# A change to a kernel

A Trainium2 kernel in raw Bass. Each change is traced through the code before it is run; then its result is given, and at the end why.

## The inputs

From the reference program:

~~~python
kernel_name = 'mk_metaformer_d1_conv_nchw256_42d1e8'
~~~

The reference program's inputs, by name, type and shape:

~~~text
x: float32 [4, 256, 64, 64]
L0_conv_wq: float32 [64, 256]
L0_conv_bq: float32 [64]
L0_conv_wk: float32 [64, 256]
L0_conv_bk: float32 [64]
L0_conv_wv: float32 [256, 256]
L0_conv_bv: float32 [256]
L0_ffn_attention_mask: float32 [8, 1, 1, 4096]
L0_ffn_wr: float32 [256, 1]
L0_ffn_br: float32 [1]
L0_ffn_w1: float32 [256, 1024]
L0_ffn_b1: float32 [1024]
L0_ffn_w2: float32 [1024, 256]
L0_ffn_b2: float32 [256]
~~~

## The kernel

This version passes the check below. Parts that the changes do not touch are left out, as marked.

~~~python
from contextlib import ExitStack
import concourse.bass as bass
from concourse import mybir
F32 = mybir.dt.float32
F16 = mybir.dt.float16
I32 = mybir.dt.int32
U32 = mybir.dt.uint32
ALU = mybir.AluOpType
ACT = mybir.ActivationFunctionType
AX = mybir.AxisListType
P = 128
B = 4
N = 4096
C = 256
D = 64
HID = 1024
CC = C // P
HC = HID // P
NT = N // P
KEEP = N // 2
QB = 256
QT = QB // P
NB = N // QB
BLOCKS = B * NB
AHEAD = NB + 1
STEPS = NT // 2
UNITS = QT * (N // 512)
VW = 514
VLO = 258
ROWS = B * KEEP
FB = 256
FT = FB // P
NF = ROWS // FB
RING = 4
NI = NF // RING
SHIFT = 6.0
UNIT_OF = [1, 2, 1, 1, 1, 2, 1, 1, 2, 1, 1, 1, 1, 0, 0, 0]
assert sum(UNIT_OF) == UNITS and len(UNIT_OF) == STEPS
BIG = 100000.0
def build(nc, x, wq, wk, wv, bq, bk, bv, wr, br, w1, b1, w2, b2, out):
    ctx = ExitStack()
    with ctx:
        def sb(name, shape, dt):
            return ctx.enter_context(nc.sbuf_tensor(name, shape, dt))
        def sem(name):
            return ctx.enter_context(nc.semaphore(name))
        packed = nc.dram_tensor("packed", (ROWS, 2), F32, kind="Internal").ap()
        ln_rows = nc.dram_tensor("ln_rows", (B * N, C), F32, kind="Internal").ap()
        x_v = x.rearrange("(k t p) c -> k p t c", p=P, t=QT)
# ... lines 50 to 55 left out
        wq_s = sb("wq_s", [P, 2, CC, P], F16)
        wk_s = sb("wk_s", [P, 2, CC, P], F16)
        wv_s = sb("wv_s", [P, 2, CC, C], F16)
        w1_s = sb("w1_s", [P, 2, CC, HID], F16)
        w2_s = sb("w2_s", [P, 2, HC, C], F16)
        bq_s = sb("bq_s", [P, 1], F32)
        bk_s = sb("bk_s", [P, 1], F32)
        br_s = sb("br_s", [P, 1], F32)
        b1_s = sb("b1_s", [P, HC], F32)
        bv_s = sb("bv_s", [P, QT, C], F32)
        wr_s = sb("wr_s", [P, C], F32)
        b2_s = sb("b2_s", [P, FT, C], F32)
        ka = [sb(f"ka{i}", [P, N], F16) for i in range(2)]
        kb = [sb(f"kb{i}", [P, N], F16) for i in range(2)]
        qa = [sb(f"qa{i}", [P, N], F16) for i in range(2)]
        qb = [sb(f"qb{i}", [P, N], F16) for i in range(2)]
        vs = [sb(f"vs{i}", [P, NT, VW], F16) for i in range(2)]
        xp = sb("xp", [P, QT, C], F32)
        xr = sb("xr", [P, QT, C], F32)
        y32 = sb("y32", [P, QT, C], F32)
        yhl = sb("yhl", [P, 2, QT, C], F16)
        yt = sb("yt", [P, 2, CC, QB], F16)
        st = sb("st", [P, QT, 6], F32)
        mv = sb("mv", [P, QT, 2], F32)
        ve = sb("ve", [P, QT], F32)
        rstd = sb("rstd", [P, QT], F32)
        mhalf = sb("mhalf", [P, QT], F32)
        p32 = sb("p32", [P, 2, 2, QB], F32)
# ... lines 84 to 90 left out
        tb = sb("tb", [P, QT, C], F32)
# ... lines 92 to 96 left out
        wjunk = sb("wjunk", [P, QT, C], F32)
        lnb = sb("lnb", [P, QT, C], F32)
        res = sb("res", [P, QT, C], F32)
# ... lines 100 to 137 left out
        h32, hhi, hlo = p32, phi, plo
        yb = tb
        zb = sb("zb", [P, 2, FT, C], F32)
        stage = vs[1][:, :, :].rearrange("p a b -> p (a b)").bitcast(F32)
        sizes = [CC * P, CC * P, CC * C, CC * HID, HC * C]
        starts = [sum(sizes[:i]) for i in range(len(sizes))]
        staged = [stage[:, a:a + n] for a, n in zip(starts, sizes)]
        split = [w[:, :, :, :].rearrange("p h a b -> p h (a b)") for w in (wq_s, wk_s, wv_s, w1_s, w2_s)]
        bank = [ctx.enter_context(nc.psum_tensor(f"bank{i}", [P, 512], F32)) for i in range(8)]
        s_bank = [bank[0], bank[1]]
        m_bank = [bank[2], bank[3]]
        o_bank = [bank[4], bank[5]]
        r_bank = bank[6]
        p_bank = bank[7]
        h_bank = [bank[0], bank[1]]
        y_bank = [bank[2], bank[3]]
        x_bank = bank[4]
        def f16(b):
            return b[:, :].bitcast(F16)
        weights_in = sem("weights_in")
        xp_in = sem("xp_in")
        xr_in = sem("xr_in")
        consts = sem("consts")
        waits_settled = sem("waits_settled")
        consts_dve = sem("consts_dve")
        w_hi = sem("w_hi")
        w_lo = sem("w_lo")
        var_ready = sem("var_ready")
        dve_p = sem("dve_p")
        rstd_ready = sem("rstd_ready")
        y_ready = sem("y_ready")
        yhi_ready = sem("yhi_ready")
        ylo_ready = sem("ylo_ready")
        t_done = sem("t_done")
        yt_ready = sem("yt_ready")
        kq_done = sem("kq_done")
        kqhi_ready = sem("kqhi_ready")
        kqlo_ready = sem("kqlo_ready")
        v_done = sem("v_done")
        vhi_ready = sem("vhi_ready")
        vlo_ready = sem("vlo_ready")
# ... lines 179 to 218 left out
        E_N = 9
        P_N = 2 * QT
        own_order = [0]
        ROUTE_PARTS = 11
        ROUTE_AT = {0: 0, 2: 1, 4: 2, 6: 3, 8: 4, 10: 5}
        RC_N = 10
        WEIGHTS = 14 * 16
        CONSTS_DVE = 10
        def settled(eng):
            eng.sem_inc(waits_settled, 1)
        block = ctx.enter_context(nc.Block())
        @block.sync
        def _(sp):
            for k, w in enumerate((wq, wk, wv, w1, w2)):
                sp.dma_start(staged[k], w).then_inc(weights_in, 16)
            for s, w in ((bq_s, bq), (bk_s, bk), (br_s, br), (b1_s, b1), (wr_s, wr)):
                sp.dma_start(s[:, :], w).then_inc(weights_in, 16)
            for s, w in ((bv_s, bv), (b2_s, b2)):
                for i in range(2):
                    sp.dma_start(s[:, i, :], w).then_inc(weights_in, 16)
            def of_block(view, k):
                return view[bass.ds(k, 1)].rearrange("k p t c -> p (k t) c")
            def load_projected(h):
                sp.wait_ge(y_ready, h * QT + QT)
                sp.dma_start(xp[:, :, :], of_block(x_v, h)).then_inc(xp_in, 16)
            def load_residual(k):
                sp.wait_ge(dve_e, k * E_N + 3)
                sp.dma_start(xr[:, :, :], of_block(x_v, k)).then_inc(xr_in, 16)
            def store_ln(k):
                sp.wait_ge(ln_ready, k * QT + QT)
                sp.dma_start(of_block(ln_v, k), lnb[:, :, :]).then_inc(ln_out, 16)
            def store_sum(k):
                sp.wait_ge(res_ready, k + 2)
                sp.dma_start(of_block(out_v, k), res[:, :, :]).then_inc(res_out, 16)
            with sp.Fori(0, AHEAD + 1) as h:
                load_projected(h)
            load_residual(0)
            load_projected(AHEAD + 1)
            with sp.Fori(1, BLOCKS - AHEAD - 1) as k:
                load_residual(k)
                load_projected(k + AHEAD + 1)
                store_ln(k - 1)
                store_sum(k - 1)
            with sp.Fori(BLOCKS - AHEAD - 1, BLOCKS) as k:
                load_residual(k)
                store_ln(k - 1)
                store_sum(k - 1)
            store_ln(BLOCKS - 1)
            store_sum(BLOCKS - 1)
            sp.wait_ge(pack_out, (B - 1) * NT * 16)
            def load_ids(f, ring):
                sp.dma_start(idw[:, ring, :, :],
                             packed_v[bass.ds(f, 1)].rearrange("f p t c -> p (f t) c")).then_inc(id_in[ring], 16)
            def load_ids_of(i):
                for ring in range(RING):
                    sp.wait_ge(z_out[ring], i * (FT * 16))
                    load_ids(i * RING + ring, ring)
            for ring in range(RING):
                load_ids(ring, ring)
            with sp.Fori(1, NI - NI // B) as i:
                load_ids_of(i)
            sp.wait_ge(pack_out, B * NT * 16)
            with sp.Fori(NI - NI // B, NI) as i:
                load_ids_of(i)
            sp.wait_ge(ln_out, BLOCKS * 16 + 16)
            sp.wait_ge(res_out, BLOCKS * 16 + 16)
            for ring in range(RING):
                sp.wait_ge(z_out[ring], NI * FT * 16)
        @block.gpsimd
        def _(pool):
            G = nc.gpsimd
# ... lines 290 to 292 left out
            G.iota(cand_i[:, :], pattern=[[1, 15]], base=1, channel_multiplier=0).then_inc(consts, 1)
            pool.wait_ge(consts, 4)
            G.affine_select(out=ident[:, :], in_=ident[:, :], compare_op=ALU.not_equal, fill=1.0,
                            base=0, pattern=[[-1, P]], channel_multiplier=1).then_inc(consts, 1)
            G.affine_select(out=tri16[:, :], in_=tri16[:, :], compare_op=ALU.is_ge, fill=1.0,
                            base=0, pattern=[[-1, P]], channel_multiplier=1).then_inc(consts, 1)
            def project_rstd(h):
                pool.wait_ge(var_ready, h + 1)
                G.tensor_tensor(rstd[:, :], ve[:, :], mhalf[:, :], ALU.pow).then_inc(rstd_ready, 1)
            def project_lo(h):
                pool.wait_ge(yhi_ready, h + 1)
                pool.wait_ge(t_done, h + 1)
                G.tensor_tensor(yhl[:, 1, :, :], y32[:, :, :], yhl[:, 0, :, :], ALU.subtract).then_inc(ylo_ready, 1)
            def end_rstd(k):
                pool.wait_ge(evar_ready, k + 1)
                G.tensor_tensor(erstd[:, :], eve[:, :], mhalf[:, :], ALU.pow).then_inc(erstd_ready, 1)
            def residual(k):
                pool.wait_ge(xr_in, k * 16 + 16)
                G.tensor_tensor(xr[:, :, :], xr[:, :, :], bv_s[:, :, :], ALU.add).then_inc(xr_ready, 1)
            def end_sum(k):
                pool.wait_ge(ln_ready, k * QT + QT)
                pool.wait_ge(res_out, k * 16 + 16)
                G.tensor_tensor(res[:, :, :], tb[:, :, :], lnb[:, :, :], ALU.add).then_inc(res_ready, 1)
            def pack(tiles):
                for t in tiles:
                    G.indirect_dma_start(
                        out=packed, out_offset=bass.IndirectOffsetOnAxis(ap=rowi[:, t:t + 1].bitcast(U32), axis=0),
                        in_=pk[:, t, :], in_offset=None, bounds_check=ROWS - 1, oob_is_err=False,
                    ).then_inc(pack_out, 16)
            def attend(k, first, projects):
                if projects:
                    project_rstd(k + AHEAD)
                if not first:
                    end_rstd(k - 1)
                residual(k)
                if projects:
                    project_lo(k + AHEAD)
                if not first:
                    end_sum(k - 1)
            pool.wait_ge(weights_in, WEIGHTS)
            pool.wait_ge(consts_dve, CONSTS_DVE)
            project_rstd(0)
            project_lo(0)
            with pool.Fori(1, AHEAD) as h:
                project_rstd(h)
                project_lo(h)
            attend(0, True, True)
            with pool.Fori(1, NB) as k:
                attend(k, False, True)
            for b in range(1, B):
                for nb in range(3):
                    attend(b * NB + nb, False, b < B - 1)
                pool.wait_ge(rows_ready, b)
                for nb in range(3, 11):
                    pack(range((nb - 3) * 4, (nb - 2) * 4))
                    attend(b * NB + nb, False, b < B - 1)
                pool.wait_ge(pack_out, b * NT * 16)
                with pool.Fori(11, NB - 1) as nb:
                    attend(b * NB + nb, False, b < B - 1)
# ... lines 352 to 354 left out
            def gather(f, i, ring):
                pool.wait_ge(id_in[ring], i * 16 + 16)
                if not (isinstance(f, int) and f < 2):
                    pool.wait_ge(tlo_ready, f - 1)
                    settled(pool)
                for t in range(FT):
# ... lines 361 to 365 left out
            def scatter(f, ring):
                pool.wait_ge(z_ready, f * FT + FT)
                settled(pool)
                for t in range(FT):
# ... lines 370 to 373 left out
                    ).then_inc(z_out[ring], 16)
            pool.wait_ge(ln_out, BLOCKS * 16 + 16)
            pool.wait_ge(res_out, BLOCKS * 16 + 16)
            def mlp(i, packs, last):
                for ring in range(RING):
# ... lines 379 to 385 left out
            mlp(0, None, False)
            pool.wait_ge(rows_ready, B)
            for i in range(1, 5):
                mlp(i, (i - 1) * 8, False)
# ... lines 390 to 392 left out
        @block.scalar
        def _(act):
            A = nc.scalar
            act.wait_ge(weights_in, WEIGHTS)
            for s, w in zip(staged, split):
                A.copy(w[:, 0, :], s).then_inc(w_hi, 1)
            def y_hi(h):
                act.wait_ge(y_ready, h * QT + QT + 2)
                act.wait_ge(t_done, h + 1)
                A.copy(yhl[:, 0, :, :], y32[:, :, :]).then_inc(yhi_ready, 1)
            def y_t(h):
                act.wait_ge(t_done, h + 2)
                A.copy(yt[:, :, :, :].rearrange("p h c n -> p (h c n)"), f16(p_bank)).then_inc(yt_ready, 1)
            def kq_hi(h, par, nb):
                cols = bass.ds(nb * QB, QB)
                act.wait_ge(kq_done, h + 1)
                A.activation(ka[par][:, cols], p_bank[:, 0:QB], ACT.Identity, bias=bk_s[:, 0:1])
                A.activation(qb[par][:, cols], p_bank[:, QB:2 * QB], ACT.Identity, bias=bq_s[:, 0:1])
                A.activation(qa[par][0:D, cols], p_bank[0:D, QB:2 * QB], ACT.Identity, bias=bq_s[0:D, 0:1]
                             ).then_inc(kqhi_ready, 1)
            def v_hi(h, par, nb):
                act.wait_ge(v_done, h + 1)
                A.copy(vs[par][:, bass.ds(nb * QT, QT), 0:C], p_bank[:, :].rearrange("p (t c) -> p t c", t=QT)
                       ).then_inc(vhi_ready, 1)
            def exponent(t, j):
                act.wait_ge(s_done, t + 1)
                act.wait_ge(lo_done, t + 1)
                A.activation(p32[:, j % 2, :, :].rearrange("p m n -> p (m n)"), s_bank[j % 2][:, :], ACT.Exp
                             ).then_inc(exp_done, 1)
            def p_hi(t, j):
                act.wait_ge(exp_done, t + 3)
                act.wait_ge(pv_done, t + 1)
                A.copy(phi[:, j % 4, :, :], p32[:, j % 2, :, :]).then_inc(hi_done, 1)
            def evacuate(k):
                act.wait_ge(pv_done, k * STEPS + STEPS + 4)
                for i in range(QT):
                    last = A.copy(oe[:, i, :], o_bank[i][:, 0:C + 1])
                last.then_inc(o_read, 1)
            def row(k, par, nb):
                act.wait_ge(row_done, k + 1)
                A.copy(qb[par][D:D + 1, bass.ds(nb * QB, QB)], r_bank[D:D + 1, 0:QB]).then_inc(row_ready, 1)
            def attend(k, following, projected, first=False):
                for j in range(STEPS):
                    t = k * STEPS + j
                    p_hi(t, j)
                    if j + 1 < STEPS or following:
                        exponent(t + 1, (j + 1) % STEPS)
                    if j == 0 and not first:
                        evacuate(k - 1)
                    if j == 13 and following:
                        row(k + 1, *following)
                    if projected:
                        if j == 5:
                            y_hi(k + AHEAD)
                        elif j == 9:
                            y_t(k + AHEAD)
                        elif j == 11:
                            kq_hi(k + AHEAD, *projected)
                        elif j == 14:
                            v_hi(k + AHEAD, *projected)
            y_hi(0)
            y_t(0)
            with act.Fori(0, NB) as h:
                y_hi(h + 1)
                kq_hi(h, 0, h)
                v_hi(h, 0, h)
                y_t(h + 1)
            kq_hi(NB, 1, 0)
            v_hi(NB, 1, 0)
            row(0, 0, 0)
            exponent(0, 0)
            for b in range(B):
# ... lines 465 to 471 left out
            def row_hi(f, ring, i):
                act.wait_ge(f_in[ring], (i + 1) * (FT * 16))
                act.wait_ge(ft_done, f + 1)
                A.copy(thl[:, 0, :, :], rowb[:, ring % 2, :, :]).then_inc(thi_ready, 1)
            def mlp(f, ring, i, last):
                for p in range(HC // 2):
                    q = f * (HC // 2) + p
                    act.wait_ge(h_done, q + 1)
                    act.wait_ge(hlo_ready, q + 1)
                    A.activation(h32[:, p % 2, 0, :], h_bank[p % 2][:, 0:FB], ACT.Gelu_apprx_tanh,
                                 bias=b1_s[:, 2 * p:2 * p + 1])
                    A.activation(h32[:, p % 2, 1, :], h_bank[p % 2][:, FB:2 * FB], ACT.Gelu_apprx_tanh,
                                 bias=b1_s[:, 2 * p + 1:2 * p + 2]).then_inc(gelu_done, 1)
                    act.wait_ge(gelu_done, q + 3)
                    act.wait_ge(w2_done, q + 1)
# ... lines 487 to 496 left out
        def _(dve):
            V = nc.vector
            for s, n in ((y_ready, 2), (ylo_ready, 1), (t_done, 1), (vlo_ready, 1), (exp_done, 2), (lo_done, 2),
# ... lines 500 to 502 left out
                dve.sem_inc(s, n)
            V.memset(ones16[:, :], 1.0).then_inc(consts_dve, 1)
            V.memset(mhalf[:, :], -0.5).then_inc(consts_dve, 1)
            V.memset(zeros[:, :], 0.0).then_inc(consts_dve, 1)
            V.memset(rbase[:, :], 0.0).then_inc(consts_dve, 1)
            dve.wait_ge(consts, 6)
            V.tensor_copy(cand1[:, :], cand_i[:, :]).then_inc(consts_dve, 1)
            V.tensor_copy(tokf[:, :], tok[:, :]).then_inc(consts_dve, 1)
            for n, (s, w) in enumerate(zip(staged, split)):
                dve.wait_ge(w_hi, n + 1)
                V.tensor_tensor(w[:, 1, :], s, w[:, 0, :], ALU.subtract).then_inc(w_lo, 1)
            dve.wait_ge(w_lo, 5)
            for i in range(2):
                V.memset(vs[i][:, :, C:C + 1], 1.0).then_inc(consts_dve, 1)
                V.memset(kb[i][D:D + 1, :], 1.0).then_inc(consts_dve, 1)
            def variance(h):
                dve.wait_ge(xp_in, h * 16 + 16)
                for t in range(QT):
                    V.bn_stats(st[:, t, :], xp[:, t, :]).then_inc(dve_p, 1)
            def var_eps(h):
                dve.wait_ge(dve_p, h * P_N + QT)
                settled(dve)
                for t in range(QT):
                    V.bn_aggr(mv[:, t, :], st[:, t, :]).then_inc(dve_p, 1)
                dve.wait_ge(dve_p, h * P_N + 2 * QT)
                V.tensor_scalar(ve[:, :], mv[:, :, 1], 1e-6, None, ALU.add).then_inc(var_ready, 1)
            def normalise(h):
                dve.wait_ge(rstd_ready, h + 1)
                dve.wait_ge(ylo_ready, h + 1)
                for t in range(QT):
                    V.tensor_scalar(y32[:, t, :], xp[:, t, :], mv[:, t, 0:1], rstd[:, t:t + 1],
                                    ALU.subtract, ALU.mult).then_inc(y_ready, 1)
            def kq_lo(h, par, nb):
                cols = bass.ds(nb * QB, QB)
                dve.wait_ge(kqhi_ready, h + 1)
                V.scalar_tensor_tensor(out=kb[par][0:D, cols], in0=p_bank[0:D, 0:QB], scalar=bk_s[0:D, 0:1],
                                       in1=ka[par][0:D, cols], op0=ALU.add, op1=ALU.subtract)
                V.scalar_tensor_tensor(out=qa[par][D:2 * D, cols], in0=p_bank[D:2 * D, QB:2 * QB],
                                       scalar=bq_s[D:2 * D, 0:1], in1=qb[par][D:2 * D, cols],
                                       op0=ALU.add, op1=ALU.subtract).then_inc(kqlo_ready, 1)
            def v_lo(h, par, nb):
                dve.wait_ge(vhi_ready, h + 1)
                tiles = bass.ds(nb * QT, QT)
                V.tensor_tensor(vs[par][:, tiles, VLO:VLO + C], p_bank[:, :].rearrange("p (t c) -> p t c", t=QT),
                                vs[par][:, tiles, 0:C], ALU.subtract).then_inc(vlo_ready, 1)
            def p_lo(t, j):
                dve.wait_ge(hi_done, t + 1)
                V.tensor_tensor(plo[:, j % 4, :, :], p32[:, j % 2, :, :], phi[:, j % 4, :, :],
                                ALU.subtract).then_inc(lo_done, 1)
            def unit_max(k, u):
                dve.wait_ge(m_done, k * UNITS + u + 1)
                V.tensor_reduce(mpart[:, u // 8, u % 8:u % 8 + 1], m_bank[u % 2][:, :], AX.X, ALU.max
                                ).then_inc(m_read, 1)
            def row_max(k):
                dve.wait_ge(m_read, k * UNITS + UNITS + 2)
                V.tensor_reduce(mrow[:, :], mpart[:, :, :], AX.X, ALU.max).then_inc(dve_m, 1)
                dve.wait_ge(dve_m, k + 1)
                V.tensor_scalar(negm[:, :], mrow[:, :], -1.0, SHIFT, ALU.mult, ALU.add).then_inc(negm_ready, 1)
            def end_block(k, nb, part):
                e0 = k * E_N + E_N
# ... lines 563 to 599 left out
            PART_AT = {1: 0, 2: 1, 4: 2, 5: 3, 6: 4, 7: 5, 8: 6}
            def attend(k, following, projected, ended, routed=None):
                u = 0
                for j in range(STEPS):
                    p_lo(k * STEPS + j, j)
                    if following:
                        for _ in range(UNIT_OF[j]):
                            unit_max(k + 1, u)
                            u += 1
                        if UNIT_OF[j] and u == UNITS:
                            row_max(k + 1)
                    if j in PART_AT and ended is not None:
                        end_block(k - 1, ended, PART_AT[j])
                    if projected:
                        if j == 0:
                            variance(k + AHEAD)
                        elif j == 3:
                            var_eps(k + AHEAD)
                        elif j == 4:
                            normalise(k + AHEAD)
                        elif j == 12:
                            kq_lo(k + AHEAD, *projected)
                        elif j == 15:
                            v_lo(k + AHEAD, *projected)
                    if routed and j in ROUTE_AT and routed[1] + ROUTE_AT[j] < ROUTE_PARTS:
                        route(routed[0], routed[1] + ROUTE_AT[j])
            def route(b, part):
                def own(ins):
                    ins.then_inc(dve_r, 1)
                    own_order[0] += 1
                    dve.wait_ge(dve_r, own_order[0])
# ... lines 631 to 641 left out
                def rank_of(col_sums, prefix):
                    own(V.tensor_tensor_scan(csum[:, :], zeros[:, :], col_sums, 0.0, ALU.add, ALU.add))
                    own(V.tensor_tensor(cexc[:, :], csum[:, :], col_sums, ALU.subtract))
                    own(V.tensor_tensor(rank[:, :], cexc[:, :], prefix, ALU.add))
# ... lines 646 to 699 left out
                    own(V.tensor_tensor(rowf[:, :], rowf[:, :], take[:, :], ALU.add))
                    own(V.tensor_scalar(rbase[:, :], rbase[:, :], float(KEEP), None, ALU.add))
                    V.tensor_copy(rowi[:, :], rowf[:, :]).then_inc(rows_ready, 1)
            variance(0)
            var_eps(0)
            normalise(0)
            with dve.Fori(0, NB) as h:
                variance(h + 1)
                var_eps(h + 1)
                normalise(h + 1)
                kq_lo(h, 0, h)
                v_lo(h, 0, h)
            kq_lo(NB, 1, 0)
            v_lo(NB, 1, 0)
            for u in range(UNITS):
                unit_max(0, u)
            row_max(0)
# ... lines 717 to 732 left out
            def row_lo(f, ring):
                dve.wait_ge(thi_ready, f + 1)
                V.tensor_tensor(thl[:, 1, :, :], rowb[:, ring % 2, :, :], thl[:, 0, :, :], ALU.subtract
                                ).then_inc(tlo_ready, 1)
            def rows_t(f, ring):
                dve.wait_ge(ft_done, f + 2)
                V.tensor_copy(tt[:, ring % 2, :, :, :].rearrange("p h c n -> p (h c n)"), f16(x_bank)
                              ).then_inc(tt_ready, 1)
# ... lines 741 to 777 left out
        @block.tensor
        def _(pe):
            mm = nc.tensor.matmul
            pe.wait_ge(w_lo, 5)
            pe.wait_ge(consts, 6)
            pe.wait_ge(consts_dve, CONSTS_DVE)
            TERMS = ((0, 0), (0, 1), (1, 0))
            def transpose_y(h):
                pe.wait_ge(ylo_ready, h + 2)
                pe.wait_ge(vlo_ready, h + 1)
                for s in range(2):
                    for c in range(CC):
                        for t in range(QT):
                            at = (s * CC + c) * QB + t * P
                            last = nc.tensor.transpose(f16(p_bank)[:, at:at + P], yhl[:, s, t, c * P:(c + 1) * P],
                                                       ident[:, :])
                last.then_inc(t_done, 1)
            def project_kq(h):
                pe.wait_ge(yt_ready, h + 1)
                for s, w in enumerate((wk_s, wq_s)):
                    for n, (a, c2) in enumerate(TERMS):
                        for c in range(CC):
                            last = mm(p_bank[:, s * QB:(s + 1) * QB], w[:, a, c, :], yt[:, c2, c, :],
                                      start=(n == 0 and c == 0), stop=(n == 2 and c == CC - 1))
                last.then_inc(kq_done, 1)
            def project_v(h):
                pe.wait_ge(kqlo_ready, h + 1)
                for t in range(QT):
                    for n, (a, c2) in enumerate(TERMS):
                        for c in range(CC):
                            last = mm(p_bank[:, t * C:(t + 1) * C], yt[:, a, c, t * P:(t + 1) * P], wv_s[:, c2, c, :],
                                      start=(n == 0 and c == 0), stop=(n == 2 and c == CC - 1))
                last.then_inc(v_done, 1)
            def scores(t, par, nb, j):
                pe.wait_ge(exp_done, t + 1)
                cols = bass.ds(nb * QB, QB)
                for m in range(2):
                    keys = slice((2 * j + m) * P, (2 * j + m + 1) * P)
                    o = s_bank[j % 2][:, m * QB:(m + 1) * QB]
                    mm(o, ka[par][:, keys], qa[par][:, cols], start=True, stop=False)
                    last = mm(o, kb[par][0:D + 1, keys], qb[par][0:D + 1, cols], start=False, stop=True)
                last.then_inc(s_done, 1)
            def unit(k, par, nb, u):
                pe.wait_ge(m_read, k * UNITS + u + 1)
                mm(m_bank[u % 2][:, :], qa[par][:, bass.ds(nb * QB + (u // 8) * P, P)],
                   ka[par][:, (u % 8) * 512:(u % 8 + 1) * 512], start=True, stop=True).then_inc(m_done, 1)
            def max_row(k):
                pe.wait_ge(negm_ready, k + 1)
                for i in range(QT):
                    last = mm(r_bank[D:D + 1, i * P:(i + 1) * P], negm[:, i:i + 1], ident[:, :], start=True, stop=True)
                last.then_inc(row_done, 1)
            def p_v(t, par, j):
                pe.wait_ge(lo_done, t + 3)
                for m in range(2):
                    v_hi1 = vs[par][:, 2 * j + m, 0:C + 1]
# ... lines 833 to 854 left out
            def attend(k, par, nb, following, projects, routed=None):
                u = 0
                for j in range(STEPS):
                    t = k * STEPS + j
                    if j + 2 < STEPS:
                        scores(t + 2, par, nb, j + 2)
                    elif following:
                        if j == STEPS - 2:
                            pe.wait_ge(row_ready, k + 2)
                        scores(t + 2, *following, j + 2 - STEPS)
                    if following:
                        for _ in range(UNIT_OF[j]):
                            unit(k + 1, *following, u)
                            u += 1
                        if j == 13:
                            max_row(k + 1)
                    if j == 0:
                        pe.wait_ge(o_read, k + 1)
                    p_v(t, par, j)
                    if projects:
                        if j == 7:
                            transpose_y(k + AHEAD)
                        elif j == 9:
                            project_kq(k + AHEAD)
                        elif j == 12:
                            project_v(k + AHEAD)
                    if routed and j in ROUTE_AT and routed[1] + ROUTE_AT[j] < RC_N:
                        route_sums(routed[0], routed[1] + ROUTE_AT[j])
            def image_ready(b):
                pe.wait_ge(kqlo_ready, b * NB + NB)
                pe.wait_ge(vlo_ready, b * NB + NB + 1)
            transpose_y(0)
            with pe.Fori(0, NB) as h:
                project_kq(h)
                project_v(h)
                transpose_y(h + 1)
            project_kq(NB)
            project_v(NB)
            image_ready(0)
            for u in range(UNITS):
                unit(0, 0, 0, u)
            max_row(0)
            pe.wait_ge(row_ready, 1)
            for j in range(2):
                scores(j, 0, 0, j)
# ... lines 900 to 912 left out
            def transpose_rows(f):
                pe.wait_ge(tlo_ready, f + 1)
                pe.wait_ge(tt_ready, f + 1)
                for h in range(2):
                    for c in range(CC):
# ... lines 918 to 967 left out
def kernel(**inputs):
# ... lines 969 to 972 left out
    wide = lambda v, n: np.ascontiguousarray(np.broadcast_to(v.reshape(1, -1), (P, n)))
    def by_rows(w):
        k, n = w.shape
        return np.ascontiguousarray(w.reshape(k // P, P, n).transpose(1, 0, 2).reshape(P, -1))
    def twice(v):
        return np.ascontiguousarray(np.concatenate([v, v], axis=-1))
    arrays = {
# ... lines 980 to 985 left out
        "bv": wide(a["L0_conv_bv"], C),
        "wr": wide(a["L0_ffn_wr"], C),
        "br": wide(a["L0_ffn_br"], 1),
        "w1": by_rows(a["L0_ffn_w1"]),
        "b1": np.ascontiguousarray(a["L0_ffn_b1"].reshape(HC, P).T),
        "w2": by_rows(a["L0_ffn_w2"]),
        "b2": wide(a["L0_ffn_b2"], C),
    }
    nc = bacc.Bacc("TRN2", target_bir_lowering=False, num_devices=1)
    args = {k: nc.dram_tensor(f"in_{k}", v.shape, F32, kind="ExternalInput").ap() for k, v in arrays.items()}
    args["out"] = nc.dram_tensor("out_rows", (B * N, C), F32, kind="ExternalOutput").ap()
# ... lines 997 to 1001 left out
~~~

## The check

Each version is built for the chip and then run in the instruction-level simulator with its race detector on. The run must end, and the outputs must be finite and agree with the reference within bounds. A version can fail by a data race, a semaphore race, a deadlock, NaN or inf, wrong values, a read of memory that it has not written, or a refusal by the build. The simulator fills memory that was never written with NaN and refuses most reads of bytes that still belong to an earlier tile.

## Change 1, to the kernel above

~~~diff
--- before.py
+++ after.py
@@ -33,11 +33,14 @@
 NF = ROWS // FB
 RING = 4
 NI = NF // RING
+MLP_W = CC * HID + HC * C
+PAIRS = NB // 2
+PIECE = MLP_W // PAIRS
 SHIFT = 6.0
 UNIT_OF = [1, 2, 1, 1, 1, 2, 1, 1, 2, 1, 1, 1, 1, 0, 0, 0]
 assert sum(UNIT_OF) == UNITS and len(UNIT_OF) == STEPS
 BIG = 100000.0
-def build(nc, x, wq, wk, wv, bq, bk, bv, wr, br, w1, b1, w2, b2, out):
+def build(nc, x, wq, wk, wv, bq, bk, bv, wr, br, w12, b1, b2, out):
     ctx = ExitStack()
     with ctx:
         def sb(name, shape, dt):
@@ -56,8 +59,9 @@
         wq_s = sb("wq_s", [P, 2, CC, P], F16)
         wk_s = sb("wk_s", [P, 2, CC, P], F16)
         wv_s = sb("wv_s", [P, 2, CC, C], F16)
-        w1_s = sb("w1_s", [P, 2, CC, HID], F16)
-        w2_s = sb("w2_s", [P, 2, HC, C], F16)
+        w12_s = sb("w12_s", [P, 2, MLP_W], F16)
+        w1_s = w12_s[:, :, 0:CC * HID].rearrange("p h (a b) -> p h a b", a=CC)
+        w2_s = w12_s[:, :, CC * HID:MLP_W].rearrange("p h (a b) -> p h a b", a=HC)
         bq_s = sb("bq_s", [P, 1], F32)
         bk_s = sb("bk_s", [P, 1], F32)
         br_s = sb("br_s", [P, 1], F32)
@@ -138,23 +142,33 @@
         h32, hhi, hlo = p32, phi, plo
         yb = tb
         zb = sb("zb", [P, 2, FT, C], F32)
-        stage = vs[1][:, :, :].rearrange("p a b -> p (a b)").bitcast(F32)
-        sizes = [CC * P, CC * P, CC * C, CC * HID, HC * C]
+        def halves(b, a):
+            return b[:, :, :].rearrange("p t c -> p (t c)").bitcast(F16).rearrange("p (h a n) -> p h a n", h=2, a=a)
+        xp2 = [xp, lnb]
+        y322 = [y32, tb]
+        yhl2 = [yhl, halves(res, QT)]
+        yt2 = [yt, halves(wjunk, CC)]
+        sizes = [CC * P, CC * P, CC * C]
         starts = [sum(sizes[:i]) for i in range(len(sizes))]
+        stage = p32[:, :, :, :].rearrange("p a b c -> p (a b c)")
         staged = [stage[:, a:a + n] for a, n in zip(starts, sizes)]
-        split = [w[:, :, :, :].rearrange("p h a b -> p h (a b)") for w in (wq_s, wk_s, wv_s, w1_s, w2_s)]
+        split = [w[:, :, :, :].rearrange("p h a b -> p h (a b)") for w in (wq_s, wk_s, wv_s)]
+        mlp_stage = vs[1][:, QT:NT, :].rearrange("p a b -> p (a b)").bitcast(F32)
         bank = [ctx.enter_context(nc.psum_tensor(f"bank{i}", [P, 512], F32)) for i in range(8)]
         s_bank = [bank[0], bank[1]]
         m_bank = [bank[2], bank[3]]
         o_bank = [bank[4], bank[5]]
         r_bank = bank[6]
         p_bank = bank[7]
+        t_bank2, kq_bank2, v_bank2 = s_bank, m_bank, o_bank
         h_bank = [bank[0], bank[1]]
         y_bank = [bank[2], bank[3]]
         x_bank = bank[4]
         def f16(b):
             return b[:, :].bitcast(F16)
         weights_in = sem("weights_in")
+        smalls_in = sem("smalls_in")
+        mlp_w_in = sem("mlp_w_in")
         xp_in = sem("xp_in")
         xr_in = sem("xr_in")
         consts = sem("consts")
@@ -222,25 +236,26 @@
         ROUTE_PARTS = 11
         ROUTE_AT = {0: 0, 2: 1, 4: 2, 6: 3, 8: 4, 10: 5}
         RC_N = 10
-        WEIGHTS = 14 * 16
-        CONSTS_DVE = 10
+        WEIGHTS = 5 * 16
+        SMALLS = 7 * 16
+        CONSTS_DVE = 9
         def settled(eng):
             eng.sem_inc(waits_settled, 1)
         block = ctx.enter_context(nc.Block())
         @block.sync
         def _(sp):
-            for k, w in enumerate((wq, wk, wv, w1, w2)):
-                sp.dma_start(staged[k], w).then_inc(weights_in, 16)
-            for s, w in ((bq_s, bq), (bk_s, bk), (br_s, br), (b1_s, b1), (wr_s, wr)):
-                sp.dma_start(s[:, :], w).then_inc(weights_in, 16)
-            for s, w in ((bv_s, bv), (b2_s, b2)):
-                for i in range(2):
-                    sp.dma_start(s[:, i, :], w).then_inc(weights_in, 16)
             def of_block(view, k):
                 return view[bass.ds(k, 1)].rearrange("k p t c -> p (k t) c")
+            def load_first(h, r):
+                if not isinstance(h, int) or h > 0:
+                    sp.wait_ge(y_ready, h * QT)
+                sp.dma_start(xp2[r][:, :, :], of_block(x_v, h)).then_inc(xp_in, 16)
             def load_projected(h):
                 sp.wait_ge(y_ready, h * QT + QT)
                 sp.dma_start(xp[:, :, :], of_block(x_v, h)).then_inc(xp_in, 16)
+            def load_piece(i):
+                cols = bass.ds(i * PIECE, PIECE)
+                sp.dma_start(mlp_stage[:, cols], w12[:, cols]).then_inc(mlp_w_in, 16)
             def load_residual(k):
                 sp.wait_ge(dve_e, k * E_N + 3)
                 sp.dma_start(xr[:, :, :], of_block(x_v, k)).then_inc(xr_in, 16)
@@ -250,8 +265,25 @@
             def store_sum(k):
                 sp.wait_ge(res_ready, k + 2)
                 sp.dma_start(of_block(out_v, k), res[:, :, :]).then_inc(res_out, 16)
-            with sp.Fori(0, AHEAD + 1) as h:
-                load_projected(h)
+            for k, w in enumerate((wk, wq, wv)):
+                sp.dma_start(staged[(1, 0, 2)[k]], w).then_inc(weights_in, 16)
+                if k == 0:
+                    load_first(0, 0)
+            for s, w in ((bq_s, bq), (bk_s, bk)):
+                sp.dma_start(s[:, :], w).then_inc(weights_in, 16)
+            load_first(1, 1)
+            load_piece(0)
+            with sp.Fori(1, PAIRS) as i:
+                for r in range(2):
+                    load_first(2 * i + r, r)
+                load_piece(i)
+            load_first(NB, 0)
+            for s, w in ((br_s, br), (b1_s, b1), (wr_s, wr)):
+                sp.dma_start(s[:, :], w).then_inc(smalls_in, 16)
+            for s, w in ((bv_s, bv), (b2_s, b2)):
+                for i in range(2):
+                    sp.dma_start(s[:, i, :], w).then_inc(smalls_in, 16)
+            load_projected(AHEAD)
             load_residual(0)
             load_projected(AHEAD + 1)
             with sp.Fori(1, BLOCKS - AHEAD - 1) as k:
@@ -299,6 +331,12 @@
             def project_rstd(h):
                 pool.wait_ge(var_ready, h + 1)
                 G.tensor_tensor(rstd[:, :], ve[:, :], mhalf[:, :], ALU.pow).then_inc(rstd_ready, 1)
+            def first_lo(h, r):
+                pool.wait_ge(yhi_ready, h + 1)
+                if not isinstance(h, int) or h > 0:
+                    pool.wait_ge(t_done, h)
+                G.tensor_tensor(yhl2[r][:, 1, :, :], y322[r][:, :, :], yhl2[r][:, 0, :, :], ALU.subtract
+                                ).then_inc(ylo_ready, 1)
             def project_lo(h):
                 pool.wait_ge(yhi_ready, h + 1)
                 pool.wait_ge(t_done, h + 1)
@@ -329,13 +367,21 @@
                     project_lo(k + AHEAD)
                 if not first:
                     end_sum(k - 1)
-            pool.wait_ge(weights_in, WEIGHTS)
             pool.wait_ge(consts_dve, CONSTS_DVE)
             project_rstd(0)
-            project_lo(0)
-            with pool.Fori(1, AHEAD) as h:
-                project_rstd(h)
-                project_lo(h)
+            project_rstd(1)
+            for h in range(2):
+                first_lo(h, h)
+                project_rstd(h + 2)
+            with pool.Fori(1, PAIRS - 1) as i:
+                for r in range(2):
+                    first_lo(2 * i + r, r)
+                    project_rstd(2 * i + r + 2)
+            first_lo(NB - 2, 0)
+            project_rstd(NB)
+            first_lo(NB - 1, 1)
+            first_lo(NB, 0)
+            pool.wait_ge(smalls_in, SMALLS)
             attend(0, True, True)
             with pool.Fori(1, NB) as k:
                 attend(k, False, True)
@@ -393,9 +439,14 @@
         @block.scalar
         def _(act):
             A = nc.scalar
-            act.wait_ge(weights_in, WEIGHTS)
-            for s, w in zip(staged, split):
-                A.copy(w[:, 0, :], s).then_inc(w_hi, 1)
+            def first_y_hi(h, r):
+                act.wait_ge(y_ready, h * QT + QT + 2)
+                if not isinstance(h, int) or h > 0:
+                    act.wait_ge(t_done, h)
+                A.copy(yhl2[r][:, 0, :, :], y322[r][:, :, :]).then_inc(yhi_ready, 1)
+            def first_y_t(h, r):
+                act.wait_ge(t_done, h + 2)
+                A.copy(yt2[r][:, :, :, :].rearrange("p h c n -> p (h c n)"), f16(t_bank2[r])).then_inc(yt_ready, 1)
             def y_hi(h):
                 act.wait_ge(y_ready, h * QT + QT + 2)
                 act.wait_ge(t_done, h + 1)
@@ -403,16 +454,16 @@
             def y_t(h):
                 act.wait_ge(t_done, h + 2)
                 A.copy(yt[:, :, :, :].rearrange("p h c n -> p (h c n)"), f16(p_bank)).then_inc(yt_ready, 1)
-            def kq_hi(h, par, nb):
+            def kq_hi(h, par, nb, kq_bank=p_bank):
                 cols = bass.ds(nb * QB, QB)
                 act.wait_ge(kq_done, h + 1)
-                A.activation(ka[par][:, cols], p_bank[:, 0:QB], ACT.Identity, bias=bk_s[:, 0:1])
-                A.activation(qb[par][:, cols], p_bank[:, QB:2 * QB], ACT.Identity, bias=bq_s[:, 0:1])
-                A.activation(qa[par][0:D, cols], p_bank[0:D, QB:2 * QB], ACT.Identity, bias=bq_s[0:D, 0:1]
+                A.activation(ka[par][:, cols], kq_bank[:, 0:QB], ACT.Identity, bias=bk_s[:, 0:1])
+                A.activation(qb[par][:, cols], kq_bank[:, QB:2 * QB], ACT.Identity, bias=bq_s[:, 0:1])
+                A.activation(qa[par][0:D, cols], kq_bank[0:D, QB:2 * QB], ACT.Identity, bias=bq_s[0:D, 0:1]
                              ).then_inc(kqhi_ready, 1)
-            def v_hi(h, par, nb):
+            def v_hi(h, par, nb, v_bank=p_bank):
                 act.wait_ge(v_done, h + 1)
-                A.copy(vs[par][:, bass.ds(nb * QT, QT), 0:C], p_bank[:, :].rearrange("p (t c) -> p t c", t=QT)
+                A.copy(vs[par][:, bass.ds(nb * QT, QT), 0:C], v_bank[:, :].rearrange("p (t c) -> p t c", t=QT)
                        ).then_inc(vhi_ready, 1)
             def exponent(t, j):
                 act.wait_ge(s_done, t + 1)
@@ -450,15 +501,31 @@
                             kq_hi(k + AHEAD, *projected)
                         elif j == 14:
                             v_hi(k + AHEAD, *projected)
-            y_hi(0)
-            y_t(0)
-            with act.Fori(0, NB) as h:
-                y_hi(h + 1)
-                kq_hi(h, 0, h)
-                v_hi(h, 0, h)
-                y_t(h + 1)
-            kq_hi(NB, 1, 0)
-            v_hi(NB, 1, 0)
+            def first(h, r, behind):
+                kq_hi(h, 0, h, kq_bank2[r])
+                first_y_t(h + 1, 1 - r)
+                if behind > 1:
+                    first_y_hi(h + 2, r)
+                v_hi(h, 0, h, v_bank2[r])
+            def piece_hi(i):
+                act.wait_ge(mlp_w_in, i * 16 + 16)
+                cols = bass.ds(i * PIECE, PIECE)
+                A.copy(w12_s[:, 0, cols], mlp_stage[:, cols]).then_inc(w_hi, 1)
+            first_y_hi(0, 0)
+            act.wait_ge(weights_in, WEIGHTS)
+            for s, w in zip(staged, split):
+                A.copy(w[:, 0, :], s).then_inc(w_hi, 1)
+            first_y_t(0, 0)
+            first_y_hi(1, 1)
+            with act.Fori(0, PAIRS - 1) as i:
+                for r in range(2):
+                    first(2 * i + r, r, NB)
+                piece_hi(i)
+            for r in range(2):
+                first(NB - 2 + r, r, 2 - r)
+            piece_hi(PAIRS - 1)
+            kq_hi(NB, 1, 0, kq_bank2[0])
+            v_hi(NB, 1, 0, v_bank2[0])
             row(0, 0, 0)
             exponent(0, 0)
             for b in range(B):
@@ -508,17 +575,13 @@
             dve.wait_ge(consts, 6)
             V.tensor_copy(cand1[:, :], cand_i[:, :]).then_inc(consts_dve, 1)
             V.tensor_copy(tokf[:, :], tok[:, :]).then_inc(consts_dve, 1)
-            for n, (s, w) in enumerate(zip(staged, split)):
-                dve.wait_ge(w_hi, n + 1)
-                V.tensor_tensor(w[:, 1, :], s, w[:, 0, :], ALU.subtract).then_inc(w_lo, 1)
-            dve.wait_ge(w_lo, 5)
+            V.memset(vs[0][:, :, C:C + 1], 1.0).then_inc(consts_dve, 1)
             for i in range(2):
-                V.memset(vs[i][:, :, C:C + 1], 1.0).then_inc(consts_dve, 1)
                 V.memset(kb[i][D:D + 1, :], 1.0).then_inc(consts_dve, 1)
-            def variance(h):
+            def variance(h, x_in=xp):
                 dve.wait_ge(xp_in, h * 16 + 16)
                 for t in range(QT):
-                    V.bn_stats(st[:, t, :], xp[:, t, :]).then_inc(dve_p, 1)
+                    V.bn_stats(st[:, t, :], x_in[:, t, :]).then_inc(dve_p, 1)
             def var_eps(h):
                 dve.wait_ge(dve_p, h * P_N + QT)
                 settled(dve)
@@ -532,18 +595,25 @@
                 for t in range(QT):
                     V.tensor_scalar(y32[:, t, :], xp[:, t, :], mv[:, t, 0:1], rstd[:, t:t + 1],
                                     ALU.subtract, ALU.mult).then_inc(y_ready, 1)
-            def kq_lo(h, par, nb):
+            def first_normalise(h, r):
+                dve.wait_ge(rstd_ready, h + 1)
+                if not isinstance(h, int) or h > 0:
+                    dve.wait_ge(ylo_ready, h)
+                for t in range(QT):
+                    V.tensor_scalar(y322[r][:, t, :], xp2[r][:, t, :], mv[:, t, 0:1], rstd[:, t:t + 1],
+                                    ALU.subtract, ALU.mult).then_inc(y_ready, 1)
+            def kq_lo(h, par, nb, kq_bank=p_bank):
                 cols = bass.ds(nb * QB, QB)
                 dve.wait_ge(kqhi_ready, h + 1)
-                V.scalar_tensor_tensor(out=kb[par][0:D, cols], in0=p_bank[0:D, 0:QB], scalar=bk_s[0:D, 0:1],
+                V.scalar_tensor_tensor(out=kb[par][0:D, cols], in0=kq_bank[0:D, 0:QB], scalar=bk_s[0:D, 0:1],
                                        in1=ka[par][0:D, cols], op0=ALU.add, op1=ALU.subtract)
-                V.scalar_tensor_tensor(out=qa[par][D:2 * D, cols], in0=p_bank[D:2 * D, QB:2 * QB],
+                V.scalar_tensor_tensor(out=qa[par][D:2 * D, cols], in0=kq_bank[D:2 * D, QB:2 * QB],
                                        scalar=bq_s[D:2 * D, 0:1], in1=qb[par][D:2 * D, cols],
                                        op0=ALU.add, op1=ALU.subtract).then_inc(kqlo_ready, 1)
-            def v_lo(h, par, nb):
+            def v_lo(h, par, nb, v_bank=p_bank):
                 dve.wait_ge(vhi_ready, h + 1)
                 tiles = bass.ds(nb * QT, QT)
-                V.tensor_tensor(vs[par][:, tiles, VLO:VLO + C], p_bank[:, :].rearrange("p (t c) -> p t c", t=QT),
+                V.tensor_tensor(vs[par][:, tiles, VLO:VLO + C], v_bank[:, :].rearrange("p (t c) -> p t c", t=QT),
                                 vs[par][:, tiles, 0:C], ALU.subtract).then_inc(vlo_ready, 1)
             def p_lo(t, j):
                 dve.wait_ge(hi_done, t + 1)
@@ -700,17 +770,40 @@
                     own(V.tensor_tensor(rowf[:, :], rowf[:, :], take[:, :], ALU.add))
                     own(V.tensor_scalar(rbase[:, :], rbase[:, :], float(KEEP), None, ALU.add))
                     V.tensor_copy(rowi[:, :], rowf[:, :]).then_inc(rows_ready, 1)
-            variance(0)
-            var_eps(0)
-            normalise(0)
-            with dve.Fori(0, NB) as h:
-                variance(h + 1)
-                var_eps(h + 1)
-                normalise(h + 1)
-                kq_lo(h, 0, h)
-                v_lo(h, 0, h)
-            kq_lo(NB, 1, 0)
-            v_lo(NB, 1, 0)
+            def first(h, r, behind):
+                if behind > 1:
+                    first_normalise(h + 2, r)
+                kq_lo(h, 0, h, kq_bank2[r])
+                if behind > 2:
+                    variance(h + 3, xp2[1 - r])
+                    var_eps(h + 3)
+                v_lo(h, 0, h, v_bank2[r])
+            def piece_lo(i):
+                dve.wait_ge(w_hi, len(split) + i + 1)
+                cols = bass.ds(i * PIECE, PIECE)
+                V.tensor_tensor(w12_s[:, 1, cols], mlp_stage[:, cols], w12_s[:, 0, cols], ALU.subtract
+                                ).then_inc(w_lo, 1)
+            for h in range(2):
+                variance(h, xp2[h])
+                var_eps(h)
+                first_normalise(h, h)
+            variance(2)
+            var_eps(2)
+            for n, (s, w) in enumerate(zip(staged, split)):
+                dve.wait_ge(w_hi, n + 1)
+                V.tensor_tensor(w[:, 1, :], s, w[:, 0, :], ALU.subtract).then_inc(w_lo, 1)
+            with dve.Fori(0, PAIRS - 1) as i:
+                for r in range(2):
+                    first(2 * i + r, r, NB)
+                piece_lo(i)
+            for r in range(2):
+                first(NB - 2 + r, r, 2 - r)
+            piece_lo(PAIRS - 1)
+            kq_lo(NB, 1, 0, kq_bank2[0])
+            v_lo(NB, 1, 0, v_bank2[0])
+            dve.wait_ge(w_lo, len(split) + PAIRS)
+            V.memset(vs[1][:, :, C:C + 1], 1.0)
+            dve.wait_ge(smalls_in, SMALLS)
             for u in range(UNITS):
                 unit_max(0, u)
             row_max(0)
@@ -778,36 +871,55 @@
         @block.tensor
         def _(pe):
             mm = nc.tensor.matmul
-            pe.wait_ge(w_lo, 5)
             pe.wait_ge(consts, 6)
             pe.wait_ge(consts_dve, CONSTS_DVE)
             TERMS = ((0, 0), (0, 1), (1, 0))
-            def transpose_y(h):
-                pe.wait_ge(ylo_ready, h + 2)
-                pe.wait_ge(vlo_ready, h + 1)
+            def y_transposes(to, y):
                 for s in range(2):
                     for c in range(CC):
                         for t in range(QT):
                             at = (s * CC + c) * QB + t * P
-                            last = nc.tensor.transpose(f16(p_bank)[:, at:at + P], yhl[:, s, t, c * P:(c + 1) * P],
+                            last = nc.tensor.transpose(f16(to)[:, at:at + P], y[:, s, t, c * P:(c + 1) * P],
                                                        ident[:, :])
                 last.then_inc(t_done, 1)
-            def project_kq(h):
-                pe.wait_ge(yt_ready, h + 1)
+            def kq_products(to, y):
                 for s, w in enumerate((wk_s, wq_s)):
                     for n, (a, c2) in enumerate(TERMS):
                         for c in range(CC):
-                            last = mm(p_bank[:, s * QB:(s + 1) * QB], w[:, a, c, :], yt[:, c2, c, :],
+                            last = mm(to[:, s * QB:(s + 1) * QB], w[:, a, c, :], y[:, c2, c, :],
                                       start=(n == 0 and c == 0), stop=(n == 2 and c == CC - 1))
                 last.then_inc(kq_done, 1)
-            def project_v(h):
-                pe.wait_ge(kqlo_ready, h + 1)
+            def v_products(to, y):
                 for t in range(QT):
                     for n, (a, c2) in enumerate(TERMS):
                         for c in range(CC):
-                            last = mm(p_bank[:, t * C:(t + 1) * C], yt[:, a, c, t * P:(t + 1) * P], wv_s[:, c2, c, :],
+                            last = mm(to[:, t * C:(t + 1) * C], y[:, a, c, t * P:(t + 1) * P], wv_s[:, c2, c, :],
                                       start=(n == 0 and c == 0), stop=(n == 2 and c == CC - 1))
                 last.then_inc(v_done, 1)
+            def first_transpose(h, r):
+                pe.wait_ge(ylo_ready, h + 2)
+                if not isinstance(h, int) or h > 1:
+                    pe.wait_ge(yt_ready, h - 1)
+                y_transposes(t_bank2[r], yhl2[r])
+            def first_kq(h, r):
+                pe.wait_ge(yt_ready, h + 1)
+                if not isinstance(h, int) or h > 1:
+                    pe.wait_ge(kqlo_ready, h - 1)
+                kq_products(kq_bank2[r], yt2[r])
+            def first_v(h, r):
+                if not isinstance(h, int) or h > 0:
+                    pe.wait_ge(vlo_ready, h)
+                v_products(v_bank2[r], yt2[r])
+            def transpose_y(h):
+                pe.wait_ge(ylo_ready, h + 2)
+                pe.wait_ge(vlo_ready, h + 1)
+                y_transposes(p_bank, yhl)
+            def project_kq(h):
+                pe.wait_ge(yt_ready, h + 1)
+                kq_products(p_bank, yt)
+            def project_v(h):
+                pe.wait_ge(kqlo_ready, h + 1)
+                v_products(p_bank, yt)
             def scores(t, par, nb, j):
                 pe.wait_ge(exp_done, t + 1)
                 cols = bass.ds(nb * QB, QB)
@@ -883,14 +995,25 @@
             def image_ready(b):
                 pe.wait_ge(kqlo_ready, b * NB + NB)
                 pe.wait_ge(vlo_ready, b * NB + NB + 1)
-            transpose_y(0)
-            with pe.Fori(0, NB) as h:
-                project_kq(h)
-                project_v(h)
-                transpose_y(h + 1)
-            project_kq(NB)
-            project_v(NB)
-            image_ready(0)
+            def first(h, r, behind):
+                first_v(h, r)
+                first_kq(h + 1, 1 - r)
+                if behind > 1:
+                    first_transpose(h + 2, r)
+            first_transpose(0, 0)
+            first_transpose(1, 1)
+            pe.wait_ge(w_lo, len(split))
+            first_kq(0, 0)
+            for h in range(2):
+                first(h, h, NB)
+            with pe.Fori(1, PAIRS - 1) as i:
+                for r in range(2):
+                    first(2 * i + r, r, NB)
+            for r in range(2):
+                first(NB - 2 + r, r, 2 - r)
+            first_v(NB, 0)
+            pe.wait_ge(kqlo_ready, AHEAD)
+            pe.wait_ge(vlo_ready, AHEAD + 1)
             for u in range(UNITS):
                 unit(0, 0, 0, u)
             max_row(0)
@@ -986,9 +1109,8 @@
         "bv": wide(a["L0_conv_bv"], C),
         "wr": wide(a["L0_ffn_wr"], C),
         "br": wide(a["L0_ffn_br"], 1),
-        "w1": by_rows(a["L0_ffn_w1"]),
+        "w12": np.ascontiguousarray(np.concatenate([by_rows(a["L0_ffn_w1"]), by_rows(a["L0_ffn_w2"])], axis=1)),
         "b1": np.ascontiguousarray(a["L0_ffn_b1"].reshape(HC, P).T),
-        "w2": by_rows(a["L0_ffn_w2"]),
         "b2": wide(a["L0_ffn_b2"], C),
     }
     nc = bacc.Bacc("TRN2", target_bir_lowering=False, num_devices=1)
~~~

### Trace

1. Hunks in order.
   - Constants: `MLP_W`=2·1024+8·256=4096, `PAIRS`=8, `PIECE`=512. Arguments: `w1`,`w2` become `w12`.
   - Buffers: `w12_s` with views `w1_s`,`w2_s`. Second halves are `xp2`=[xp,lnb], `y322`=[y32,tb], `yhl2`=[yhl,res], `yt2`=[yt,wjunk]. The small weights are staged in `p32`, the MLP weights in `vs[1][:, 2:32]`.
   - PSUM: `t_bank2`=s_bank, `kq_bank2`=m_bank, `v_bank2`=o_bank. New semaphores are `smalls_in` and `mlp_w_in`. `WEIGHTS`=80, `SMALLS`=112, `CONSTS_DVE`=9.
   - SP: `load_first`, `load_piece`, reordered constants. Pool: `first_lo`, rstd ahead. Act: `first_y_hi`, `first_y_t`, `first`, `piece_hi`. DVE: `first_normalise`, `first`, `piece_lo`, late memset of vs[1]. PE: `first_transpose`, `first_kq`, `first_v`, new prologue. Host: concatenated `w12`.

2. Sizes. The staged weights take 256+256+512=1024 fp32, and `p32` holds 2·2·256=1024. `mlp_stage` has 30·514/2=7710 fp32 and needs 4096. `halves` takes 512 fp32 as 1024 fp16, shaped (2,2,256), which matches both `yhl` and `yt`. Weight storage stays at 2·4096 fp16. The space holds.

3. Constant counts. `weights_in` gets wk, wq, wv, bq, bk = 5 DMAs. `smalls_in` gets br, b1, wr and 2+2 = 7. `consts_dve` gets 4 memsets, 2 copies, 1 vs[0] memset and 2 kb memsets = 9. Each wait on these asks for the whole total. `staged[(1,0,2)[k]]` puts wk in slot 1, which `split` names wk_s. Right.

4. Can `normalise` overwrite a live y322? The initial ylo_ready is 1. `first_normalise(2,0)` waits ylo_ready>=2, so lo(0) is done, and lo(0) itself waited for hi(0). At h=16 it waits 16, so lo(14) is done. `first_y_hi(2,0)` waits t_done>=2: the initial 1 plus transpose(0). Thus yhl2[0] is free. rstd is rewritten for h+3 only after var_ready reaches h+4, which follows normalise(h+2) on DVE. Clean.

5. PE banks. `first_transpose(2,0)` waits yt_ready>=1, so y_t(0) has read s_bank[0]. `first_kq(2,0)` waits kqlo_ready>=1, so kq_lo(0) is done. `first_v(2,0)` waits vlo_ready>=2: the initial 1 plus v_lo(0). At h=16 the waits are yt_ready 15, kqlo_ready 15 and vlo_ready 16, each naming h=14. Does `first_y_t(h+1,1-r)` overwrite yt2 while v(h-1) reads it? Act has already passed v_hi(h-1), which waited v_done>=h. No bank conflict is found. After the prologue PE waits kqlo_ready>=17 and vlo_ready>=18, and only then reuses banks 2 to 5; bank 0 was drained before kq(16), by yt_ready>=17.

6. Is there a cycle? Trip h=0: DVE normalise(2) needs rstd(2). Pool issues it after lo(0), which needs y_hi(0), available before the weights. kq_lo(0) needs kq(0), which needs y_t(0) and w_lo>=3. variance(3) needs load 3, allowed at y_ready>=6 after normalise(1). Pool lo(1) precedes rstd(3), lo(2) follows, and PE transpose(2) comes after v(0) and kq(1). Middle trip h=7: the same, with normalise(9) behind lo(7). Last trips: h=14 does normalise(16) without variance(17), and h=15 does neither. Pool ends lo(14), rstd(16), lo(15), lo(16). It drains without deadlock.

7. Steady-state handover. load_projected(17) waits y_ready>=36, which is 2+2·17, so normalise(16) is done with xp. project_lo(17) waits t_done>=18, so transposes 0 to 16 are done. normalise(17) waits ylo_ready>=18, lo(16) done. The counts agree.

8. MLP staging against vs[1]. v_hi(16) writes tiles 0 and 1, while staging begins at tile 2. The memset of column 256 follows `dve.wait_ge(w_lo, 11)`, which is 3+8. Act passes all eight `piece_hi` before any later vs[1] fill. The overlap is closed. The first exponent writes p32 only after row_done, which comes behind all DVE subtractions from that stage.

9. DMA buffer reuse. `load_first(h)` waits y_ready>=2h, where 2+2(h-1)=2h means normalise(h-2) is done. For h=2 that is 4, so xp is free. The bytes are safe against their previous reader, but this also lets two loads run at once.

10. What do waits on `xp_in` prove with two loads in flight? SP issues load 0 with +16 on xp_in. `load_first(1,1)` waits y_ready>=2, which the initial DVE increment alone supplies, and issues load 1 with +16 on the same xp_in. `variance(0)` waits xp_in>=16. The Trainium skill (DMA: Bandwidth & Descriptors) says a DMA's 16 comes from engines finishing independently, that completion is not FIFO per issuing engine, and that two DMAs in flight sharing a semaphore can let a wait pass early. So some of load 1's increments plus part of load 0's can reach 16 with xp incomplete. Nothing printed orders load 1 after load 0 completed.

11. Does this persist? Load 2 waits y_ready>=4, i.e. normalise(0), which says nothing of load 1. `variance(1)` waits xp_in>=32, which loads 1 and 2 can fill together. In a middle trip, load 8 needs only normalise(6), while load 7 may still be running; variance(7) waits 128. The old loader waited y_ready>=2h+2, i.e. normalise(h-1), which had consumed load h-1, so one load was in flight.

12. `mlp_w_in` repeats it. load_piece(0) is issued, and load_piece(1) follows once load_first(3) passes y_ready>=6, normalise(1). Act reaches `piece_hi(0)` only after v_hi(1), and waits mlp_w_in>=16. SP never waits for w_hi or mlp_w_in. Pieces 0 and 1, even 2, can be in flight together, and the 16 can be a mix. The untouched id loads use `id_in[ring]`, a semaphore per slot.

13. Hidden lines: further initial increments (500-502) and `end_block`/`route` bodies are not shown. Nothing printed there bears on xp_in or mlp_w_in.

14. Weighing: the ring counts, banks, space and order hold. The remaining fault is the shared DMA semaphore, met first at `variance(0)` on xp_in, then on every later load and on mlp_w_in. The run's values may well be right, since the queue usually finishes in order; but a detector that checks which increments can meet a wait should report it. The forecast is a semaphore race, with a pass left only if that detector treats one queue's DMAs as completing in order.

Verdict before the run: it fails with a semaphore race (chance of passing: 30 in 100).

### Result

The version failed with a semaphore race.

~~~text
SemaphoreRace: DVE (I-3597) waits for semaphore $103 xp_in >= 16, which can be met by SP (I-53) (incremented it to 16) and also by SP (I-59) (incremented it to 32): on hardware the wait may pass after either.
~~~

## Trying a fix

Step 10 found this: I-53 is load 0, I-59 is `load_first(1, 1)`, and I-3597 waits `xp_in` >= 16 in `variance(0)`. Steps 11 and 12 extend it to later loads and `mlp_w_in`. Each DMA needs the previous count complete before issue.

~~~diff
--- before.py
+++ after.py
@@ -250,4 +250,5 @@
                 if not isinstance(h, int) or h > 0:
                     sp.wait_ge(y_ready, h * QT)
+                    sp.wait_ge(xp_in, h * 16)
                 sp.dma_start(xp2[r][:, :, :], of_block(x_v, h)).then_inc(xp_in, 16)
             def load_projected(h):
@@ -277,4 +278,5 @@
                 for r in range(2):
                     load_first(2 * i + r, r)
+                sp.wait_ge(mlp_w_in, i * 16)
                 load_piece(i)
             load_first(NB, 0)
~~~

Load h now starts after all h*16 increments of its predecessors, so those of load h cannot supply an earlier count; MLP pieces gain the same order. `load_projected(17)` already follows `variance(16)`. Both added waits name DMAs issued earlier by SP, so no cycle arises. The two buffers, the banks and all totals stay. The remaining risk is another race that the first message hid, perhaps in left-out lines; a pass is likelier. Chance of passing: 82 in 100.

The patched version passed the check.

The pass bears out the `xp_in` cause; the patched version was not run on a chip. No run tested the `mlp_w_in` wait alone. The patch cures the fault but over-orders: consecutive `xp2` loads, and consecutive pieces, no longer overlap in flight, though both buffers stay. "Each DMA needs the previous count complete before issue" is too strong: two loads may overlap if each slot has its own semaphore.

## Why change 1 failed

The rule rests on the Trainium skill's DMA page: a DMA's engines finish independently, and two DMAs in flight on one semaphore can let a wait pass before the data has landed. An uncounted increment is safe once it is ordered after the wait or after the counted increments. The old `load_projected` supplied the first order, through `normalise`. That page reports stale reads on trn2, so a chip would be exposed as well (not run).

The trace in hindsight. The forecast was right, and step 10 decided it. Step 14 is false in "then on every later load": the ambiguous waits are `variance(0)` to `variance(15)`. `variance(16)` waits for 272, the total of all 17 loads issued, and load 17 waits for `y_ready` >= 36, so one load is in flight from there. Step 14's "the queue usually finishes in order" is a guess, and it goes against step 10, by which completion is not FIFO per issuing engine. Step 12's second fault, on `mlp_w_in`, was not reported in the failing run; the patched version lacks it, through `sp.wait_ge(mlp_w_in, i * 16)`. The result settles the doubt whether the detector accepts one queue's order for the increments of two loads on one semaphore: it does not. The pass of the patched version, which keeps the banks and both buffers, found nothing against steps 2 to 8.

To carry over. When a load loop is changed from one buffer to two, check for every wait on the DMA semaphore whether the next load can be issued before that wait has passed; if so, give each slot its own semaphore, or hold the next load back until the wait has passed or the earlier load's full count has arrived, as the patch does for `xp_in` and `mlp_w_in`.
